# A change to a kernel

A Trainium2 kernel in raw Bass. Each change is traced through the code before it is run; then its result is given, and at the end why.

## The inputs

The reference program's inputs, by name, type and shape:

~~~text
r_dense: float32 [512, 128]
ids: int32 [512, 26]
tbl_0: float32 [1250, 128]
tbl_1: float32 [12500, 128]
tbl_2: float32 [125000, 128]
tbl_3: float32 [1000, 128]
tbl_4: float32 [1250, 128]
tbl_5: float32 [12500, 128]
tbl_6: float32 [1250, 128]
tbl_7: float32 [12500, 128]
tbl_8: float32 [1000, 128]
tbl_9: float32 [1000, 128]
tbl_10: float32 [12500, 128]
tbl_11: float32 [1000, 128]
tbl_12: float32 [12500, 128]
tbl_13: float32 [1000, 128]
tbl_14: float32 [1250, 128]
tbl_15: float32 [1250, 128]
tbl_16: float32 [1250, 128]
tbl_17: float32 [12500, 128]
tbl_18: float32 [1000, 128]
tbl_19: float32 [1250, 128]
tbl_20: float32 [12500, 128]
tbl_21: float32 [1250, 128]
tbl_22: float32 [1250, 128]
tbl_23: float32 [1250, 128]
tbl_24: float32 [12500, 128]
tbl_25: float32 [1250, 128]
W_top1: float32 [479, 512]
b_top1: float32 [512]
W_top2: float32 [512, 256]
b_top2: float32 [256]
W_top3: float32 [256, 1]
~~~

## The kernel

This version passes the check below. Parts that the changes do not touch are left out, as marked.

~~~python
import numpy as np
import concourse.bass as bass
from concourse import mybir
from contextlib import ExitStack
P = 128
B = 512
D = 128
TILES = B // P
ROWS = [1250, 12500, 125000, 1000, 1250, 12500, 1250, 12500, 1000, 1000, 12500, 1000, 12500,
        1000, 1250, 1250, 1250, 12500, 1000, 1250, 12500, 1250, 1250, 1250, 12500, 1250]
TABLES = len(ROWS)
FEATURES = TABLES + 1
HIDDEN1, HIDDEN2 = 512, 256
N1 = HIDDEN1 // P
SELECT_PARTS = 125
SELECTED_COUNT = 12
SELECTED = sorted((f for f in range(TABLES) if ROWS[f] <= 1250), key=lambda f: ROWS[f])[:SELECTED_COUNT]
GATHERED = [f for f in range(TABLES) if f not in SELECTED]
PLACES = [ROWS[f] // SELECT_PARTS for f in SELECTED]
MAX_PLACES = max(PLACES)
CHUNK0 = [sum(PLACES[:k]) for k in range(SELECTED_COUNT + 1)]
ROW0_AT = {n: at for at, n in enumerate(sorted(set(PLACES)))}
GROUP = 4
GROUPS = -(-len(GATHERED) // GROUP)
SLOTS = 32
SLOT_FEATURE = [f + 1 for f in GATHERED] + [f + 1 for f in SELECTED] + [0]
DENSE_SLOT = FEATURES - 1
SELECT_SLOT0 = len(GATHERED)
MOVING = FEATURES - 1
FOUR = P // SLOTS
BATCH = 8
BATCHES = P // (BATCH * FOUR)
TWO = 2
PAIR_COLUMNS = TWO * MOVING
GRAM_BANKS = 4
assert BATCH * PAIR_COLUMNS <= 512
HALF = SLOTS // 2
WIDE = MOVING - HALF + 1
NARROW = HALF - 1
TAIL_COLUMNS = HALF - WIDE
BIAS_AT = WIDE * SLOTS
PACKED = 3 * P
assert BIAS_AT < PACKED and TAIL_COLUMNS * (TAIL_COLUMNS + 1) // 2 <= HALF
def packed_at(j):
    if j >= HALF:
        return SLOTS * (j - HALF)
    if j > TAIL_COLUMNS:
        w = HALF - j
        return SLOTS * w + HALF + w
    return HALF + j * (j - 1) // 2
PAIR_CHUNKS = PACKED // P
DENSE_CHUNK = PAIR_CHUNKS
CHUNKS1 = PAIR_CHUNKS + 1
WARM_UP_PRODUCTS = 3, 2
ONEHOTS = 12
IDS_BUFFERS = 3
SPREAD_FIRST = 3
PART_BUFFERS = 3
AHEAD = 2
RAW_BUFFERS = 3
WEIGHT_LOADS = 3
W1_HALVES = 1, 0
WEIGHT_COLS = CHUNKS1 * HIDDEN1 // 2
LOADS = SELECTED_COUNT + WEIGHT_LOADS
EARLY = 2 * P
LATE_PARTS = 2
ROWS_BEHIND = 2
DIRECT = 2
PAIR_TILES = 2
LAST = TILES - 1
PAIRS = TILES // PAIR_TILES
SAMPLES = PAIR_TILES * P
BANKS1 = 2
BLOCKS = N1 // BANKS1
N2 = HIDDEN2 // P
assert BLOCKS * SAMPLES == 512 and N2 == 2
def raw_landed_at(n):
    return sum(32 if m < SELECTED_COUNT else 16 for m in range(n % RAW_BUFFERS, n + 1, RAW_BUFFERS))
def behind_pe(gather):
    return min(12 * gather // 5 - 12, CHUNK0[-1])
def late_places(part):
    return range(PLACES[-1] * part // LATE_PARTS, PLACES[-1] * (part + 1) // LATE_PARTS)
def schedule():
    order = [("keep_warm", WARM_UP_PRODUCTS[0])] + [("spread_ids", k) for k in range(SPREAD_FIRST)]
    order.append(("keep_warm", WARM_UP_PRODUCTS[1]))
    for k in range(SELECTED_COUNT):
        if k == 4:
            order.append(("dense_high", 0))
        order += [("select", k), ("rows", 1 if k >= ROWS_BEHIND else 0)]
    P0, P1, P2, P3 = ([("products", BATCHES * t + n) for n in range(BATCHES)] for t in range(TILES))
    row = ("rows", 1)
    order += [
        ("weights_in", 0), ("dense_low", 0),
        ("select_late", 0), P0[0], row, ("weights_in", 1),
        ("select_late", 1), P0[1], row,
        P0[2], P0[3], ("pack", 0), P1[0], row,
        P1[1], ("pack_act", 0), ("weights_in", 2), P1[2],
        P1[3], ("pack", 1), ("pairsT", 0),
        P2[0], ("pack_act", 1), row, P2[1], ("dense", 0), ("pairsT", 1),
        P2[2], row, ("layer1", 0), row,
        P2[3], ("pack", 2),
        P3[0], ("pack_act", 2), P3[1], ("dense", 1), ("pairsT", 2),
        P3[2], P3[3], ("pack", 3), ("pack_act", 3), ("layer2", 0),
        ("pairsT", 3), ("scores", 0), ("layer1", 1), ("layer2", 1), ("scores", 1),
    ]
    group = 0
    for step, n in order:
        if step == "rows":
            for group in range(group, group + n):
                yield step, group
            group += n > 0
        else:
            yield step, n
SCHEDULE = list(schedule())
assert [n for step, n in SCHEDULE if step == "rows"] == list(range(GROUPS * TILES))
def build(nc, idx, ids_by_table, dense_t, tables, w1, w2, b2, w3, out):
    fp32, fp32r, i32 = mybir.dt.float32, mybir.dt.float32r, mybir.dt.int32
    ALU, ACT = mybir.AluOpType, mybir.ActivationFunctionType
    with ExitStack() as ctx:
        def sb(name, shape, dt=fp32):
            return ctx.enter_context(nc.sbuf_tensor(name, shape, dt))
        def sem(name):
            return ctx.enter_context(nc.semaphore(name))
        idx_sb = sb("idx_sb", [P, TILES, TABLES], i32)
        ids_rel = sb("ids_rel", [P, IDS_BUFFERS, B])
        minus_row0 = sb("minus_row0", [P, len(ROW0_AT)])
# ... lines 127 to 129 left out
        table_h = sb("table_h", [P, PART_BUFFERS, MAX_PLACES, D], fp32r)
        table_l = sb("table_l", [P, PART_BUFFERS, MAX_PLACES, D], fp32r)
        onehot = sb("onehot", [P, ONEHOTS, B], fp32r)
# ... lines 133 to 139 left out
        ids_16_stored = nc.dram_tensor("ids_16_stored", (SELECTED_COUNT, B), mybir.dt.int16).ap()
        ids_all = sb("ids_all", [P, IDS_BUFFERS, B], mybir.dt.int16)
        ids_rows = sb("ids_rows", [SELECTED_COUNT, B], i32)
        ids_rows_r = sb("ids_rows_r", [P, B], fp32r)
        ones_at = sb("ones_at", [P, SELECTED_COUNT], fp32r)
# ... lines 145 to 150 left out
        w2_h, w2_l = (onehot[:, at:at + N1 // 2, :].rearrange("p c (u n) -> p (c u) n", n=HIDDEN2)
                      for at in (0, N1 // 2))
        h1T_h, h1T_l = (onehot[:, at:at + N1 // 2, :].rearrange("p c (u n) -> p (c u) n", n=SAMPLES)
                        for at in (N1, N1 + N1 // 2))
        b2_w3 = sb("b2_w3", [P, 2, N2])
        h2T = sb("h2T", [P, N2, SAMPLES])
        y_row = sb("y_row", [1, B])
        sums = ctx.enter_context(nc.psum_tensor("sums", [P, 2, 512], fp32))
        rowsT = ctx.enter_context(nc.psum_tensor("rowsT", [P, GROUP, P], fp32))
        mlpT = ctx.enter_context(nc.psum_tensor("mlpT", [P, 512], fp32))
        gram = ctx.enter_context(nc.psum_tensor("gram", [P, GRAM_BANKS, 512], fp32))
        idx_landed = sem("idx_landed")
        ids_rows_landed = sem("ids_rows_landed")
# ... lines 164 to 169 left out
        ids_spread = sem("ids_spread")
# ... lines 171 to 178 left out
        row0_ready = sem("row0_ready")
        ids_rel_done = sem("ids_rel_done")
# ... lines 181 to 183 left out
        load_low = sem("load_low")
        dense_copied = sem("dense_copied")
        dense_high = sem("dense_high")
        dense_low = sem("dense_low")
        onehot_built = sem("onehot_built")
        chunk_selected = sem("chunk_selected")
        late_selected = sem("late_selected")
        late_copied = sem("late_copied")
        selected_copied = sem("selected_copied")
        rows_turned = sem("rows_turned")
        rows_copied = sem("rows_copied")
        products_done = sem("products_done")
        low_quadrants_copied = sem("low_quadrants_copied")
        high_quadrants_copied = sem("high_quadrants_copied")
# ... lines 198 to 209 left out
        h2_by_dve = sem("h2_by_dve")
        y_summed = sem("y_summed")
        y_done = sem("y_done")
        stored = [sem(f"stored{t}") for t in range(PAIRS)]
        def slot_view(slot, samples=slice(0, B)):
            return featT[:, samples.start // P:samples.stop // P, :, :, slot].rearrange("p t g b -> p t b g")
        def by_sample(x):
            return x.rearrange("p (t b g) -> p t b g", b=FOUR, g=P // FOUR)
        def group_slots(m):
            return range(GROUP * (m % GROUPS), min(GROUP * (m % GROUPS) + GROUP, len(GATHERED)))
        def high_low(n):
            if n < SELECTED_COUNT:
                first = DIRECT if n == 0 else 0
                return [x[0:SELECT_PARTS, n % PART_BUFFERS, first:PLACES[n], :].rearrange("p r d -> p (r d)")
                        for x in (table_h, table_l)] + [SELECT_PARTS, first * D, PLACES[n] * D]
            n -= SELECTED_COUNT
            if n < 2:
                half = slice(W1_HALVES[n] * CHUNKS1 // 2, (W1_HALVES[n] + 1) * CHUNKS1 // 2)
                return [x[:, half, :].rearrange("p c n -> p (c n)") for x in (w1_h, w1_l)] + [P, 0, WEIGHT_COLS]
            return [x.rearrange("p c n -> p (c n)") for x in (w2_h, w2_l)] + [P, 0, N1 * HIDDEN2]
        def pairsT(t):
            bank = mlpT[:, 0:PACKED] if t < LAST else gram[:, 0, 0:PACKED]
            return bank.rearrange("p (c b) -> p c b", b=P)
        def pairs_of(x, t):
            return x[:, :, P * (t % PAIR_TILES):P * (t % PAIR_TILES + 1)]
        def hidden1(g):
            return [x[:, BLOCKS * g:BLOCKS * (g + 1), :].rearrange("p c b -> p (c b)") for x in (h1T_h, h1T_l)]
        def hidden2(o):
            return (rowsT[:, 0:SAMPLES // P, :].rearrange("p f b -> p (f b)"), mlpT[:, 0:SAMPLES])[o]
        score = rowsT[0:1, 0:SAMPLES // P, :].rearrange("p f b -> p (f b)")
        def table_parts(n, first=0, end=MAX_PLACES):
            cols = slice(first * D, min(end, PLACES[n]) * D)
            src = tables[SELECTED[n]].rearrange("(p r) d -> p (r d)", r=PLACES[n])
            return [(raw[lo:hi, n % RAW_BUFFERS, cols], src[lo:hi, cols]) for lo, hi in ((0, 112), (112, SELECT_PARTS))]
        block = ctx.enter_context(nc.Block())
        @block.sync
        def _(sp):
            sp.dma_start(ids_rows[:], ids_by_table).then_inc(ids_rows_landed, 16)
            for n in range(LOADS):
                buf = n % RAW_BUFFERS
                if n == AHEAD:
                    sp.wait_ge(ids_16_ready, 1)
                    sp.dma_start(ids_16_stored, ids_16[:]).then_inc(ids_16_out, 16)
                if SPREAD_FIRST <= n < SELECTED_COUNT:
                    if n == SPREAD_FIRST:
                        sp.wait_ge(ids_16_out, 16)
                    if n >= SPREAD_FIRST + IDS_BUFFERS:
                        sp.wait_ge(ids_rel_done, n - IDS_BUFFERS + 1)
                    sp.dma_start(ids_all[:, n % IDS_BUFFERS, :], ids_16_stored[n:n + 1, :].broadcast_to([P, B])
                                 ).then_inc(ids_landed[n % IDS_BUFFERS], 16)
                if n == 0:
                    for dst, src in table_parts(0, end=DIRECT):
                        sp.dma_start(dst, src).then_inc(first_places_landed, 16)
                    for dst, src in table_parts(0, first=DIRECT):
                        sp.dma_start(dst, src).then_inc(raw_landed[0], 16)
                    continue
                if n >= RAW_BUFFERS:
                    sp.wait_ge(load_low, n - RAW_BUFFERS + 1)
                if n == RAW_BUFFERS:
                    sp.wait_ge(chunk_selected, DIRECT)
                if n < SELECTED_COUNT:
                    for dst, src in table_parts(n):
                        sp.dma_start(dst, src).then_inc(raw_landed[buf], 16)
                elif n < SELECTED_COUNT + 2:
                    half = W1_HALVES[n - SELECTED_COUNT]
                    sp.dma_start(raw[:, buf, 0:WEIGHT_COLS], w1[:, WEIGHT_COLS * half:WEIGHT_COLS * (half + 1)]
                                 ).then_inc(raw_landed[buf], 16)
                else:
                    sp.dma_start(raw[:, buf, 0:N1 * HIDDEN2], w2).then_inc(raw_landed[buf], 16)
                if n == 3:
                    sp.dma_start(denseT[:], dense_t).then_inc(dense_landed, 16)
            for at, x in enumerate((b2, w3)):
                sp.dma_start(b2_w3[:, at, :], x.rearrange("o (c p) -> p (o c)", p=P), allow_slow_non_contiguous=True
                             ).then_inc(b2_w3_landed, 16)
            out_by_pair = out.rearrange("(t b) o -> t o b", b=SAMPLES)
            for n in range(PAIRS):
                sp.wait_ge(y_done, n + 1)
                sp.dma_start(out_by_pair[n], y_row[:, SAMPLES * n:SAMPLES * (n + 1)]).then_inc(stored[n], 16)
            for n in range(PAIRS):
                sp.wait_ge(stored[n], 16)
        @block.gpsimd
        def _(pool):
            nc.gpsimd.iota(partition[:], pattern=[[1, 1]], base=0, channel_multiplier=1,
                           allow_small_or_imprecise_dtypes=True).then_inc(partition_ready, 1)
            nc.gpsimd.memset(identity[:], 0.0).then_inc(identity_zeroed, 1)
            pool.wait_ge(identity_zeroed, 1)
            nc.gpsimd.affine_select(out=identity[:], in_=identity[:], compare_op=ALU.not_equal, fill=1.0, base=0,
                                    pattern=[[-1, P]], channel_multiplier=1).then_inc(identity_ready, 1)
            pool.wait_ge(idx_landed, 16)
            for t in range(TILES):
                for s, f in enumerate(GATHERED):
                    if t >= 1:
                        pool.wait_ge(rows_landed[s], 16 * t)
                    if t >= 2:
                        pool.wait_ge(rows_turned, GROUPS * (t - 2) + s // GROUP + 1)
                    chunks = behind_pe(len(GATHERED) * t + s)
                    if chunks > 0:
                        pool.wait_ge(chunk_selected, chunks)
                    pool.indirect_dma_start(
                        rows[:, t % 2, s, :], None, tables[f],
                        bass.IndirectOffsetOnAxis(ap=idx_sb[:, t, f:f + 1], axis=0)).then_inc(rows_landed[s], 16)
        def copy_batch(copy, n, quadrants):
            t, batch = divmod(n, BATCHES)
            for b in quadrants:
                rows_of_b = slice(SLOTS * b, SLOTS * (b + 1))
                blocks = gram[rows_of_b, n % GRAM_BANKS, 0:BATCH * PAIR_COLUMNS].rearrange(
                    "p (g k) -> p g k", k=PAIR_COLUMNS)
                src = blocks[:, :, MOVING * (b % TWO):MOVING * (b % TWO + 1)].rearrange("p g j -> p j g")
                last = copy(products[rows_of_b, t % 2, :, BATCH * batch:BATCH * (batch + 1)], src)
            return last
        def pack_narrow(copy, t, columns):
            for j in columns:
                last = copy(packed[:, t % 2, packed_at(j):packed_at(j) + j], narrow[:, j - 1, 0:j])
            return last
        @block.scalar
        def _(act):
            def load_in(n):
                high, _, parts, first, cols = high_low(n)
                act.wait_ge(raw_landed[n % RAW_BUFFERS], raw_landed_at(n))
                if PART_BUFFERS <= n < SELECTED_COUNT:
                    act.wait_ge(chunk_selected, CHUNK0[n - PART_BUFFERS + 1])
                elif n == LOADS - 1:
                    act.wait_ge(late_selected, PLACES[-1])
                nc.scalar.copy(high, raw[0:parts, n % RAW_BUFFERS, first:cols]).then_inc(load_high, 1)
            def ids_in(k):
                buf, at = k % IDS_BUFFERS, ROW0_AT[PLACES[k]]
                if k < SPREAD_FIRST:
                    act.wait_ge(ids_spread, k + 1)
                    ids = gram[0:SELECT_PARTS, k, :]
                else:
                    act.wait_ge(ids_landed[buf], 16 * len(range(SPREAD_FIRST + (k - SPREAD_FIRST) % IDS_BUFFERS, k + 1,
                                                                IDS_BUFFERS)))
                    ids = ids_all[0:SELECT_PARTS, buf, :]
                if k >= IDS_BUFFERS:
                    act.wait_ge(onehot_built, CHUNK0[k - IDS_BUFFERS + 1])
                nc.scalar.activation(ids_rel[0:SELECT_PARTS, buf, :], ids, ACT.Identity,
                                     bias=minus_row0[0:SELECT_PARTS, at:at + 1]).then_inc(ids_rel_done, 1)
            act.dma_start(idx_sb[:], idx.rearrange("p (t f) -> p t f", t=TILES)).then_inc(idx_landed, 16)
            act.wait_ge(partition_ready, 1)
            for places, at in ROW0_AT.items():
                nc.scalar.activation(minus_row0[:, at:at + 1], partition[:], ACT.Identity,
                                     scale=-float(places)).then_inc(row0_ready, 1)
            act.wait_ge(row0_ready, len(ROW0_AT))
            for k in range(AHEAD):
                ids_in(k)
                load_in(k)
            for step, n in SCHEDULE:
                if step == "select":
                    if n + AHEAD < SELECTED_COUNT:
                        ids_in(n + AHEAD)
                        load_in(n + AHEAD)
                    act.wait_ge(chunk_selected, CHUNK0[n + 1])
                    samples = slice(0, B if n < SELECTED_COUNT - 1 else EARLY)
                    nc.scalar.copy(slot_view(SELECT_SLOT0 + n, samples), by_sample(sums[:, n % 2, samples])
                                   ).then_inc(selected_copied, 1)
                elif step == "select_late" and n == LATE_PARTS - 1:
                    act.wait_ge(late_selected, PLACES[-1])
                    nc.scalar.copy(slot_view(SELECT_SLOT0 + SELECTED_COUNT - 1, slice(EARLY, B)),
                                   by_sample(sums[:, SELECTED_COUNT % 2, EARLY:B])).then_inc(late_copied, 1)
                elif step == "dense_high":
                    act.wait_ge(dense_landed, 16)
                    nc.scalar.copy(dense_h[:], denseT[:]).then_inc(dense_high, 1)
                    nc.scalar.copy(slot_view(DENSE_SLOT), by_sample(denseT[:])).then_inc(dense_copied, 1)
                elif step == "weights_in":
                    load_in(SELECTED_COUNT + n)
                elif step == "rows":
                    slots = group_slots(n)
                    act.wait_ge(rows_turned, n + 1)
                    dst = featT[:, n // GROUPS, :, :, slots[0]:slots[-1] + 1]
                    nc.scalar.copy(dst.rearrange("p g b f -> p f b g"),
                                   rowsT[:, 0:len(slots), :].rearrange("p f (b g) -> p f b g", b=FOUR)
                                   ).then_inc(rows_copied, 1)
                elif step == "products":
                    act.wait_ge(products_done, n + 1)
                    if n // BATCHES >= 2:
                        act.wait_ge(narrow_turned, n // BATCHES - 1)
                    copy_batch(nc.scalar.copy, n, (0, 1)).then_inc(low_quadrants_copied, 1)
                elif step == "pack_act":
                    act.wait_ge(narrow_turned, n + 1)
                    act.wait_ge(wide_turned, n + 1)
                    pack_narrow(nc.scalar.copy, n, range(2, HALF, 2)).then_inc(packed_by_act, 1)
                elif step == "pairsT":
                    if n >= PAIR_TILES:
                        act.wait_ge(h1_summed, BANKS1 * (n // PAIR_TILES))
                    act.wait_ge(pairs_turned, n + 1)
                    nc.scalar.copy(pairs_of(pairs_h, n), pairsT(n)).then_inc(pairs_high, 1)
                elif step == "layer1":
                    for g in range(BANKS1):
                        act.wait_ge(h1_summed, BANKS1 * n + g + 1)
                        if n >= 1:
                            act.wait_ge(h2_summed, N2 * n)
                        nc.scalar.activation(hidden1(g)[0], sums[:, g, :], ACT.Relu).then_inc(h1_high, 1)
                elif step == "layer2":
                    if n == 0:
                        act.wait_ge(b2_w3_landed, 32)
                    else:
                        act.wait_ge(y_summed, n)
                    act.wait_ge(h2_summed, N2 * n + 1)
                    nc.scalar.activation(h2T[:, 0, :], hidden2(0), ACT.Relu, bias=b2_w3[:, 0, 0:1]).then_inc(h2_by_act, 1)
                elif step == "scores":
                    act.wait_ge(y_summed, n + 1)
                    nc.scalar.copy(y_row[:, SAMPLES * n:SAMPLES * (n + 1)], score).then_inc(y_done, 1)
        @block.vector
        def _(dve):
            def load_in(n):
                high, low, parts, first, cols = high_low(n)
                if PART_BUFFERS <= n < SELECTED_COUNT:
                    dve.wait_ge(chunk_selected, CHUNK0[n - PART_BUFFERS + 1])
                elif n == LOADS - 1:
                    dve.wait_ge(late_selected, PLACES[-1])
                dve.wait_ge(load_high, n + 1)
                nc.vector.tensor_tensor(low, raw[0:parts, n % RAW_BUFFERS, first:cols], high.bitcast(fp32),
                                        ALU.subtract).then_inc(load_low, 1)
            def build_onehots(k, places):
                for c in places:
                    n = CHUNK0[k] + c
                    if n >= ONEHOTS:
                        dve.wait_ge(chunk_selected, n - ONEHOTS + 1)
                    nc.vector.tensor_scalar(onehot[0:SELECT_PARTS, n % ONEHOTS, :],
                                            ids_rel[0:SELECT_PARTS, k % IDS_BUFFERS, :], float(c), None,
                                            ALU.is_equal).then_inc(onehot_built, 1)
            nc.vector.memset(packed[:, :, BIAS_AT:], 0.0).then_inc(packed_set, 1)
            dve.wait_ge(packed_set, 1)
            nc.vector.memset(packed[:, :, BIAS_AT:BIAS_AT + 1], 1.0).then_inc(packed_set, 1)
            nc.vector.memset(ids_rows_r[:].bitcast(fp32), 0.0).then_inc(ids_rows_zeroed, 1)
            dve.wait_ge(identity_ready, 1)
            nc.vector.tensor_copy(ones_at[:], identity[:, 0:SELECTED_COUNT]).then_inc(ones_ready, 1)
            dve.wait_ge(ids_rows_zeroed, 1)
            dve.wait_ge(ids_rows_landed, 16)
            nc.vector.tensor_copy(ids_rows_r[0:SELECTED_COUNT, :], ids_rows[:]).then_inc(ids_rows_ready, 1)
            nc.vector.tensor_copy(ids_16[:], ids_rows[:]).then_inc(ids_16_ready, 1)
            for step, n in SCHEDULE:
                if step == "select":
                    dve.wait_ge(ids_rel_done, n + 1)
                    middle = PLACES[n] // 2
                    build_onehots(n, range(middle))
                    if n == 0:
                        load_in(0)
                        build_onehots(n, range(middle, PLACES[n]))
                    if n + 1 < SELECTED_COUNT:
                        load_in(n + 1)
                    if n >= 1:
                        build_onehots(n, range(middle, PLACES[n]))
                    if n == SELECTED_COUNT - 1:
                        nc.vector.memset(featT[:].rearrange("p t g b s -> p (t g b) s")[:, :, FEATURES:SLOTS], 0.0
                                         ).then_inc(padding_set, 1)
                elif step == "dense_low":
                    dve.wait_ge(dense_high, 1)
                    nc.vector.tensor_tensor(dense_l[:], denseT[:], dense_h[:].bitcast(fp32),
                                            ALU.subtract).then_inc(dense_low, 1)
                elif step == "weights_in":
                    load_in(SELECTED_COUNT + n)
                elif step == "products":
                    dve.wait_ge(products_done, n + 1)
                    if n // BATCHES >= 2:
                        dve.wait_ge(narrow_turned, n // BATCHES - 1)
                    copy_batch(nc.vector.tensor_copy, n, (2, 3)).then_inc(high_quadrants_copied, 1)
                elif step == "pack":
                    dve.wait_ge(low_quadrants_copied, BATCHES * (n + 1))
                    dve.wait_ge(high_quadrants_copied, BATCHES * (n + 1))
                    if n >= 2:
                        dve.wait_ge(pairs_turned, n - 1)
                    nc.vector.transpose(packed[:, n % 2, 0:BIAS_AT],
                                        products[:, n % 2, HALF - 1:, :].rearrange("p j g -> p (j g)")
                                        ).then_inc(wide_turned, 1)
                    if n >= 1:
                        dve.wait_ge(packed_by_act, n)
                        dve.wait_ge(packed_by_dve, n)
                    nc.vector.transpose(narrow[:].rearrange("p j i -> p (j i)"),
                                        products[:, n % 2, 0:HALF - 1, :].rearrange("p j g -> p (j g)")
                                        ).then_inc(narrow_turned, 1)
                    dve.wait_ge(wide_turned, n + 1)
                    dve.wait_ge(narrow_turned, n + 1)
                    pack_narrow(nc.vector.tensor_copy, n, range(1, HALF, 2)).then_inc(packed_by_dve, 1)
# ... lines 484 to 487 left out
                elif step == "layer1":
                    for g in range(BANKS1):
                        high, low = hidden1(g)
                        dve.wait_ge(h1_high, BANKS1 * n + g + 1)
                        nc.vector.scalar_tensor_tensor(low, sums[:, g, :], 0.0, high.bitcast(fp32),
                                                       ALU.max, ALU.subtract).then_inc(h1_low, 1)
                elif step == "layer2":
                    if n == 0:
                        dve.wait_ge(b2_w3_landed, 32)
                    else:
                        dve.wait_ge(y_summed, n)
                    dve.wait_ge(h2_summed, N2 * n + 2)
                    nc.vector.tensor_scalar(h2T[:, 1, :], hidden2(1), b2_w3[:, 0, 1:2], 0.0, ALU.add, ALU.max
                                            ).then_inc(h2_by_dve, 1)
        @block.tensor
        def _(pe):
            def layer1_block(u):
                return sums[:, u // BLOCKS, SAMPLES * (u % BLOCKS):SAMPLES * (u % BLOCKS + 1)]
            groups_turned = layers2_done = pairs_begun = 0
            for step, n in SCHEDULE:
                if step == "keep_warm":
                    pe.wait_ge(identity_ready, 1)
                    for _ in range(n):
                        nc.tensor.matmul(rowsT[:, 0, :], identity[:], identity[:], start=True, stop=True)
                elif step == "spread_ids":
                    if n == 0:
                        pe.wait_ge(ones_ready, 1)
                        pe.wait_ge(ids_rows_ready, 1)
                    nc.tensor.matmul(gram[:, n, :], ones_at[:, n:n + 1].broadcast_to([P, P]),
                                     ids_rows_r[:], start=True, stop=True).then_inc(ids_spread, 1)
                elif step == "select":
                    if n >= 1:
                        pe.wait_ge(load_low, n + 1)
                    if n >= 2:
                        pe.wait_ge(selected_copied, n - 1)
                    for c in range(PLACES[n]):
                        m = CHUNK0[n] + c
                        samples = slice(0, B if n < SELECTED_COUNT - 1 else EARLY)
                        dst, hot = sums[:, n % 2, samples], onehot[0:SELECT_PARTS, m % ONEHOTS, samples]
                        if m == 0:
                            pe.wait_ge(first_places_landed, 32)
                        if m == DIRECT:
                            pe.wait_ge(load_low, 1)
                        pe.wait_ge(onehot_built, m + 1)
                        if m < DIRECT:
                            nc.tensor.matmul(dst, raw[0:SELECT_PARTS, 0, D * c:D * (c + 1)], hot.bitcast(fp32),
                                             start=(c == 0), stop=False).then_inc(chunk_selected, 1)
                        else:
                            nc.tensor.matmul(dst, table_h[0:SELECT_PARTS, n % PART_BUFFERS, c, :], hot,
                                             start=(c == 0), stop=False)
                            nc.tensor.matmul(dst, table_l[0:SELECT_PARTS, n % PART_BUFFERS, c, :], hot,
                                             start=False, stop=(c == PLACES[n] - 1)).then_inc(chunk_selected, 1)
                elif step == "select_late":
                    if n == 0:
                        pe.wait_ge(selected_copied, SELECTED_COUNT - 1)
                    for c in late_places(n):
                        hot = onehot[0:SELECT_PARTS, (CHUNK0[-2] + c) % ONEHOTS, EARLY:B]
                        dst = sums[:, SELECTED_COUNT % 2, EARLY:B]
                        for part in (table_h, table_l):
                            last = nc.tensor.matmul(
                                dst, part[0:SELECT_PARTS, (SELECTED_COUNT - 1) % PART_BUFFERS, c, :], hot,
                                start=(c == 0 and part is table_h), stop=(c == PLACES[-1] - 1 and part is table_l))
                        last.then_inc(late_selected, 1)
                elif step == "rows":
                    t = n // GROUPS
                    if n == 0:
                        pe.wait_ge(identity_ready, 1)
                    else:
                        pe.wait_ge(rows_copied, n)
                    for i, s in enumerate(group_slots(n)):
                        pe.wait_ge(rows_landed[s], 16 * (t + 1))
                        last = nc.tensor.transpose(rowsT[:, i, :], rows[:, t % 2, s, :], identity[:])
                    last.then_inc(rows_turned, 1)
                    groups_turned = n + 1
                elif step == "products":
                    t, batch = divmod(n, BATCHES)
                    if n == 0:
                        pe.wait_ge(selected_copied, SELECTED_COUNT)
                        pe.wait_ge(dense_copied, 1)
                        pe.wait_ge(padding_set, 1)
                        pe.wait_ge(ids_rel_done, SELECTED_COUNT)
                    if n == BATCHES * EARLY // P:
                        pe.wait_ge(late_copied, 1)
                    if batch == 0:
                        pe.wait_ge(rows_copied, GROUPS * (t + 1))
                    if n >= GRAM_BANKS:
                        pe.wait_ge(low_quadrants_copied, n - GRAM_BANKS + 1)
                        pe.wait_ge(high_quadrants_copied, n - GRAM_BANKS + 1)
                    for m in range(BATCH):
                        for half in range(FOUR // TWO):
# ... lines 578 to 580 left out
                            last = nc.tensor.matmul(
                                dst.rearrange("p (b j) -> p b j", b=TWO),
                                two.rearrange("p b s -> p (b s)"), two[:, :, 1:FEATURES], start=True, stop=True)
                    last.then_inc(products_done, 1)
                elif step == "dense":
                    if n == 0:
                        pe.wait_ge(dense_low, 1)
                        pe.wait_ge(late_copied, 1)
                        pe.wait_ge(load_low, SELECTED_COUNT + 1)
                    else:
                        pe.wait_ge(h1_low, BANKS1 * n)
                    d_h, d_l = (x[:, SAMPLES * n:SAMPLES * (n + 1)] for x in (dense_h, dense_l))
                    for u in range(N1):
                        w_h, w_l = (x[:, DENSE_CHUNK, P * u:P * (u + 1)] for x in (w1_h, w1_l))
# ... lines 595 to 597 left out
                elif step == "pairsT":
# ... lines 599 to 604 left out
                    if layers2_done >= 1 and n < LAST:
                        pe.wait_ge(h2_by_dve, layers2_done)
                    for c in range(PAIR_CHUNKS):
                        last = nc.tensor.transpose(pairsT(n)[:, c, :], packed[:, n % 2, P * c:P * (c + 1)], identity[:])
                    last.then_inc(pairs_turned, 1)
                    pairs_begun = n + 1
                elif step == "layer1":
# ... lines 612 to 628 left out
                elif step == "layer2":
# ... lines 630 to 632 left out
                    else:
                        pe.wait_ge(y_done, n)
                    pe.wait_ge(pairs_low, pairs_begun)
                    for g in range(BANKS1):
                        units = range(BLOCKS * g, BLOCKS * (g + 1))
                        for o in range(N2):
# ... lines 639 to 643 left out
                            if g == BANKS1 - 1:
                                pe.wait_ge(h1_low, BANKS1 * (n + 1))
                                for u in range(N1):
                                    last = nc.tensor.matmul(hidden2(o), w2_h[:, u, P * o:P * (o + 1)], h1T_l[:, u, :],
                                                            start=False, stop=(u == N1 - 1))
                                last.then_inc(h2_summed, 1)
                    layers2_done = n + 1
                elif step == "scores":
                    if n == 0:
                        pe.wait_ge(b2_w3_landed, 32)
                    pe.wait_ge(h2_by_act, n + 1)
                    nc.tensor.matmul(score, b2_w3[:, 1, 0:1], h2T[:, 0, :], start=True, stop=False)
                    pe.wait_ge(h2_by_dve, n + 1)
                    nc.tensor.matmul(score, b2_w3[:, 1, 1:2], h2T[:, 1, :], start=False, stop=True
                                     ).then_inc(y_summed, 1)
def pair_row(a, b):
    return a * (FEATURES - 1) - a * (a - 1) // 2 + (b - a - 1)
def arrange_w1(w, b):
    arranged = np.zeros((CHUNKS1 * P, HIDDEN1), w.dtype)
    for j in range(1, FEATURES):
        for i in range(j):
            arranged[packed_at(j) + i] = w[pair_row(*sorted((SLOT_FEATURE[i], SLOT_FEATURE[j])))]
    arranged[BIAS_AT] = b
    arranged[DENSE_CHUNK * P:] = w[FEATURES * (FEATURES - 1) // 2:]
    return arranged.reshape(CHUNKS1, P, HIDDEN1).transpose(1, 0, 2).reshape(P, CHUNKS1 * HIDDEN1)
def kernel(**inputs):
# ... lines 670 to 685 left out
    aps = {name: nc.dram_tensor(name, a.shape, mybir.dt.from_np(a.dtype), kind="ExternalInput").ap()
           for name, a in host.items()}
    out = nc.dram_tensor("y_out", (B, 1), mybir.dt.float32, kind="ExternalOutput").ap()
# ... lines 689 to 692 left out
~~~

## The check

Each version is built for the chip and then run in the instruction-level simulator with its race detector on. The run must end, and the outputs must be finite and agree with the reference within bounds. A version can fail by a data race, a semaphore race, a deadlock, NaN or inf, wrong values, a read of memory that it has not written, or a refusal by the build. The simulator fills memory that was never written with NaN and refuses most reads of bytes that still belong to an earlier tile.

## Change 1, to the kernel above

~~~diff
--- before.py
+++ after.py
@@ -51,7 +51,8 @@
 PAIR_CHUNKS = PACKED // P
 DENSE_CHUNK = PAIR_CHUNKS
 CHUNKS1 = PAIR_CHUNKS + 1
-WARM_UP_PRODUCTS = 3, 2
+WARM_UP_PRODUCTS = 3
+HEAD = 2
 ONEHOTS = 12
 IDS_BUFFERS = 3
 SPREAD_FIRST = 3
@@ -62,10 +63,9 @@
 W1_HALVES = 1, 0
 WEIGHT_COLS = CHUNKS1 * HIDDEN1 // 2
 LOADS = SELECTED_COUNT + WEIGHT_LOADS
-EARLY = 2 * P
-LATE_PARTS = 2
+ACT_SAMPLES = 2 * P
 ROWS_BEHIND = 2
-DIRECT = 2
+DIRECT = 3
 PAIR_TILES = 2
 LAST = TILES - 1
 PAIRS = TILES // PAIR_TILES
@@ -78,11 +78,8 @@
     return sum(32 if m < SELECTED_COUNT else 16 for m in range(n % RAW_BUFFERS, n + 1, RAW_BUFFERS))
 def behind_pe(gather):
     return min(12 * gather // 5 - 12, CHUNK0[-1])
-def late_places(part):
-    return range(PLACES[-1] * part // LATE_PARTS, PLACES[-1] * (part + 1) // LATE_PARTS)
 def schedule():
-    order = [("keep_warm", WARM_UP_PRODUCTS[0])] + [("spread_ids", k) for k in range(SPREAD_FIRST)]
-    order.append(("keep_warm", WARM_UP_PRODUCTS[1]))
+    order = [("keep_warm", WARM_UP_PRODUCTS)] + [("spread_ids", k) for k in range(SPREAD_FIRST)]
     for k in range(SELECTED_COUNT):
         if k == 4:
             order.append(("dense_high", 0))
@@ -90,11 +87,9 @@
     P0, P1, P2, P3 = ([("products", BATCHES * t + n) for n in range(BATCHES)] for t in range(TILES))
     row = ("rows", 1)
     order += [
-        ("weights_in", 0), ("dense_low", 0),
-        ("select_late", 0), P0[0], row, ("weights_in", 1),
-        ("select_late", 1), P0[1], row,
-        P0[2], P0[3], ("pack", 0), P1[0], row,
-        P1[1], ("pack_act", 0), ("weights_in", 2), P1[2],
+        P0[0], ("weights_in", 0), ("dense_low", 0), row, P0[1], ("weights_in", 1), P0[2], row,
+        P0[3], ("pack", 0), P1[0], P1[1], row,
+        ("pack_act", 0), ("weights_in", 2), P1[2],
         P1[3], ("pack", 1), ("pairsT", 0),
         P2[0], ("pack_act", 1), row, P2[1], ("dense", 0), ("pairsT", 1),
         P2[2], row, ("layer1", 0), row,
@@ -154,7 +149,8 @@
                         for at in (N1, N1 + N1 // 2))
         b2_w3 = sb("b2_w3", [P, 2, N2])
         h2T = sb("h2T", [P, N2, SAMPLES])
-        y_row = sb("y_row", [1, B])
+        y_row = sb("y_row", [1, SAMPLES])
+        y_col = sb("y_col", [P, PAIR_TILES])
         sums = ctx.enter_context(nc.psum_tensor("sums", [P, 2, 512], fp32))
         rowsT = ctx.enter_context(nc.psum_tensor("rowsT", [P, GROUP, P], fp32))
         mlpT = ctx.enter_context(nc.psum_tensor("mlpT", [P, 512], fp32))
@@ -187,8 +183,7 @@
         dense_low = sem("dense_low")
         onehot_built = sem("onehot_built")
         chunk_selected = sem("chunk_selected")
-        late_selected = sem("late_selected")
-        late_copied = sem("late_copied")
+        last_copied_by_dve = sem("last_copied_by_dve")
         selected_copied = sem("selected_copied")
         rows_turned = sem("rows_turned")
         rows_copied = sem("rows_copied")
@@ -237,6 +232,7 @@
         def hidden2(o):
             return (rowsT[:, 0:SAMPLES // P, :].rearrange("p f b -> p (f b)"), mlpT[:, 0:SAMPLES])[o]
         score = rowsT[0:1, 0:SAMPLES // P, :].rearrange("p f b -> p (f b)")
+        score_col = rowsT[:, 0, 0:PAIR_TILES]
         def table_parts(n, first=0, end=MAX_PLACES):
             cols = slice(first * D, min(end, PLACES[n]) * D)
             src = tables[SELECTED[n]].rearrange("(p r) d -> p (r d)", r=PLACES[n])
@@ -281,10 +277,11 @@
             for at, x in enumerate((b2, w3)):
                 sp.dma_start(b2_w3[:, at, :], x.rearrange("o (c p) -> p (o c)", p=P), allow_slow_non_contiguous=True
                              ).then_inc(b2_w3_landed, 16)
-            out_by_pair = out.rearrange("(t b) o -> t o b", b=SAMPLES)
-            for n in range(PAIRS):
-                sp.wait_ge(y_done, n + 1)
-                sp.dma_start(out_by_pair[n], y_row[:, SAMPLES * n:SAMPLES * (n + 1)]).then_inc(stored[n], 16)
+            sp.wait_ge(y_done, 1)
+            sp.dma_start(out[0:SAMPLES, :].rearrange("(t p) o -> p (t o)", p=P), y_col[:],
+                         allow_slow_non_contiguous=True).then_inc(stored[0], 16)
+            sp.wait_ge(y_done, 2)
+            sp.dma_start(out[SAMPLES:B, :].rearrange("b o -> o b"), y_row[:]).then_inc(stored[1], 16)
             for n in range(PAIRS):
                 sp.wait_ge(stored[n], 16)
         @block.gpsimd
@@ -329,7 +326,7 @@
                 if PART_BUFFERS <= n < SELECTED_COUNT:
                     act.wait_ge(chunk_selected, CHUNK0[n - PART_BUFFERS + 1])
                 elif n == LOADS - 1:
-                    act.wait_ge(late_selected, PLACES[-1])
+                    act.wait_ge(chunk_selected, CHUNK0[-1])
                 nc.scalar.copy(high, raw[0:parts, n % RAW_BUFFERS, first:cols]).then_inc(load_high, 1)
             def ids_in(k):
                 buf, at = k % IDS_BUFFERS, ROW0_AT[PLACES[k]]
@@ -359,13 +356,9 @@
                         ids_in(n + AHEAD)
                         load_in(n + AHEAD)
                     act.wait_ge(chunk_selected, CHUNK0[n + 1])
-                    samples = slice(0, B if n < SELECTED_COUNT - 1 else EARLY)
+                    samples = slice(0, B if n < SELECTED_COUNT - 1 else ACT_SAMPLES)
                     nc.scalar.copy(slot_view(SELECT_SLOT0 + n, samples), by_sample(sums[:, n % 2, samples])
                                    ).then_inc(selected_copied, 1)
-                elif step == "select_late" and n == LATE_PARTS - 1:
-                    act.wait_ge(late_selected, PLACES[-1])
-                    nc.scalar.copy(slot_view(SELECT_SLOT0 + SELECTED_COUNT - 1, slice(EARLY, B)),
-                                   by_sample(sums[:, SELECTED_COUNT % 2, EARLY:B])).then_inc(late_copied, 1)
                 elif step == "dense_high":
                     act.wait_ge(dense_landed, 16)
                     nc.scalar.copy(dense_h[:], denseT[:]).then_inc(dense_high, 1)
@@ -408,7 +401,7 @@
                     nc.scalar.activation(h2T[:, 0, :], hidden2(0), ACT.Relu, bias=b2_w3[:, 0, 0:1]).then_inc(h2_by_act, 1)
                 elif step == "scores":
                     act.wait_ge(y_summed, n + 1)
-                    nc.scalar.copy(y_row[:, SAMPLES * n:SAMPLES * (n + 1)], score).then_inc(y_done, 1)
+                    nc.scalar.copy(*((y_col[:], score_col) if n == 0 else (y_row[:], score))).then_inc(y_done, 1)
         @block.vector
         def _(dve):
             def load_in(n):
@@ -416,7 +409,7 @@
                 if PART_BUFFERS <= n < SELECTED_COUNT:
                     dve.wait_ge(chunk_selected, CHUNK0[n - PART_BUFFERS + 1])
                 elif n == LOADS - 1:
-                    dve.wait_ge(late_selected, PLACES[-1])
+                    dve.wait_ge(chunk_selected, CHUNK0[-1])
                 dve.wait_ge(load_high, n + 1)
                 nc.vector.tensor_tensor(low, raw[0:parts, n % RAW_BUFFERS, first:cols], high.bitcast(fp32),
                                         ALU.subtract).then_inc(load_low, 1)
@@ -440,9 +433,17 @@
             nc.vector.tensor_copy(ids_16[:], ids_rows[:]).then_inc(ids_16_ready, 1)
             for step, n in SCHEDULE:
                 if step == "select":
+                    if n == 0:
+                        dve.wait_ge(ids_spread, 1)
+                        dve.wait_ge(row0_ready, len(ROW0_AT))
+                        at = ROW0_AT[PLACES[0]]
+                        for c in range(HEAD):
+                            nc.vector.tensor_scalar(onehot[0:SELECT_PARTS, c, :], gram[0:SELECT_PARTS, 0, :],
+                                                    minus_row0[0:SELECT_PARTS, at:at + 1], float(c), ALU.add,
+                                                    ALU.is_equal).then_inc(onehot_built, 1)
                     dve.wait_ge(ids_rel_done, n + 1)
                     middle = PLACES[n] // 2
-                    build_onehots(n, range(middle))
+                    build_onehots(n, range(HEAD if n == 0 else 0, middle))
                     if n == 0:
                         load_in(0)
                         build_onehots(n, range(middle, PLACES[n]))
@@ -453,6 +454,10 @@
                     if n == SELECTED_COUNT - 1:
                         nc.vector.memset(featT[:].rearrange("p t g b s -> p (t g b) s")[:, :, FEATURES:SLOTS], 0.0
                                          ).then_inc(padding_set, 1)
+                        dve.wait_ge(chunk_selected, CHUNK0[-1])
+                        samples = slice(ACT_SAMPLES, B)
+                        nc.vector.tensor_copy(slot_view(SELECT_SLOT0 + n, samples), by_sample(sums[:, n % 2, samples])
+                                              ).then_inc(last_copied_by_dve, 1)
                 elif step == "dense_low":
                     dve.wait_ge(dense_high, 1)
                     nc.vector.tensor_tensor(dense_l[:], denseT[:], dense_h[:].bitcast(fp32),
@@ -522,8 +527,7 @@
                         pe.wait_ge(selected_copied, n - 1)
                     for c in range(PLACES[n]):
                         m = CHUNK0[n] + c
-                        samples = slice(0, B if n < SELECTED_COUNT - 1 else EARLY)
-                        dst, hot = sums[:, n % 2, samples], onehot[0:SELECT_PARTS, m % ONEHOTS, samples]
+                        dst, hot = sums[:, n % 2, :], onehot[0:SELECT_PARTS, m % ONEHOTS, :]
                         if m == 0:
                             pe.wait_ge(first_places_landed, 32)
                         if m == DIRECT:
@@ -537,17 +541,6 @@
                                              start=(c == 0), stop=False)
                             nc.tensor.matmul(dst, table_l[0:SELECT_PARTS, n % PART_BUFFERS, c, :], hot,
                                              start=False, stop=(c == PLACES[n] - 1)).then_inc(chunk_selected, 1)
-                elif step == "select_late":
-                    if n == 0:
-                        pe.wait_ge(selected_copied, SELECTED_COUNT - 1)
-                    for c in late_places(n):
-                        hot = onehot[0:SELECT_PARTS, (CHUNK0[-2] + c) % ONEHOTS, EARLY:B]
-                        dst = sums[:, SELECTED_COUNT % 2, EARLY:B]
-                        for part in (table_h, table_l):
-                            last = nc.tensor.matmul(
-                                dst, part[0:SELECT_PARTS, (SELECTED_COUNT - 1) % PART_BUFFERS, c, :], hot,
-                                start=(c == 0 and part is table_h), stop=(c == PLACES[-1] - 1 and part is table_l))
-                        last.then_inc(late_selected, 1)
                 elif step == "rows":
                     t = n // GROUPS
                     if n == 0:
@@ -566,8 +559,8 @@
                         pe.wait_ge(dense_copied, 1)
                         pe.wait_ge(padding_set, 1)
                         pe.wait_ge(ids_rel_done, SELECTED_COUNT)
-                    if n == BATCHES * EARLY // P:
-                        pe.wait_ge(late_copied, 1)
+                    if n == BATCHES * ACT_SAMPLES // P:
+                        pe.wait_ge(last_copied_by_dve, 1)
                     if batch == 0:
                         pe.wait_ge(rows_copied, GROUPS * (t + 1))
                     if n >= GRAM_BANKS:
@@ -585,7 +578,8 @@
                 elif step == "dense":
                     if n == 0:
                         pe.wait_ge(dense_low, 1)
-                        pe.wait_ge(late_copied, 1)
+                        pe.wait_ge(selected_copied, SELECTED_COUNT)
+                        pe.wait_ge(last_copied_by_dve, 1)
                         pe.wait_ge(load_low, SELECTED_COUNT + 1)
                     else:
                         pe.wait_ge(h1_low, BANKS1 * n)
@@ -652,10 +646,19 @@
                     if n == 0:
                         pe.wait_ge(b2_w3_landed, 32)
                     pe.wait_ge(h2_by_act, n + 1)
-                    nc.tensor.matmul(score, b2_w3[:, 1, 0:1], h2T[:, 0, :], start=True, stop=False)
-                    pe.wait_ge(h2_by_dve, n + 1)
-                    nc.tensor.matmul(score, b2_w3[:, 1, 1:2], h2T[:, 1, :], start=False, stop=True
-                                     ).then_inc(y_summed, 1)
+                    if n == 0:
+                        pe.wait_ge(h2_by_dve, 1)
+                        for o in range(N2):
+                            for t in range(PAIR_TILES):
+                                last = nc.tensor.matmul(score_col[:, t:t + 1], h2T[:, o, P * t:P * (t + 1)],
+                                                        b2_w3[:, 1, o:o + 1], start=(o == 0 and t == 0),
+                                                        stop=(o == N2 - 1 and t == PAIR_TILES - 1))
+                        last.then_inc(y_summed, 1)
+                    else:
+                        nc.tensor.matmul(score, b2_w3[:, 1, 0:1], h2T[:, 0, :], start=True, stop=False)
+                        pe.wait_ge(h2_by_dve, n + 1)
+                        nc.tensor.matmul(score, b2_w3[:, 1, 1:2], h2T[:, 1, :], start=False, stop=True
+                                         ).then_inc(y_summed, 1)
 def pair_row(a, b):
     return a * (FEATURES - 1) - a * (a - 1) // 2 + (b - a - 1)
 def arrange_w1(w, b):
~~~

### Trace

1. Hunks in order.
- Constants: `WARM_UP_PRODUCTS` scalar, `HEAD = 2`, `ACT_SAMPLES = 256` replaces `EARLY`, `DIRECT` 2 to 3.
- `late_places` and the second keep_warm go; `select_late` leaves the schedule, later steps are reordered.
- `y_row` shrinks to [1, 256]; new `y_col` [128, 2]; semaphore `last_copied_by_dve` replaces `late_selected`, `late_copied`.
- `score_col = rowsT[:, 0, 0:2]`; SP stores `y_col`, then `y_row`.
- ACT: `load_in(14)` waits on `chunk_selected`; last select copy covers samples 0:256; scores copy picks `y_col` or `y_row`.
- DVE: same `load_in` wait; two head one-hots built from `gram` bank 0; copy of `sums[:, 1, 256:512]`.
- PE: select writes all 512 samples; `select_late` removed; waits renamed; scores 0 becomes four one-column matmuls.

2. Numbers. Six tables have 1000 rows (8 places), then six of 1250 (10 places). `CHUNK0` = 0, 8, ..., 48, 58, ..., 108. `ROW0_AT` = {8: 0, 10: 1}. 14 tables are gathered, `GROUPS` = 4, so 16 row groups are needed. The select loop yields 10 (k = 2..11). The new tail has three `row` in its first two lines and three later: 16, so the assert holds. `products` 4 needs `rows_copied >= 8` and `products` 8 needs 12. Groups 10 and 11 precede P0[3], so `rows_copied` is 12 well before `products` 8; group 12 follows P1[1]. `products` 12 needs 16: groups 13, 14, 15 come before P3[0]. These counts are all reachable.

3. Head one-hots: who touches `gram` bank 0 at the start? `gram` is [128, 4, 512] fp32, so index 0 is one 2 KiB bank. PE writes it in `spread_ids` 0 and increments `ids_spread` to 1.
ACT reads it in `ids_in(0)`: `act.wait_ge(ids_spread, k + 1)`, then an activation on `gram[0:SELECT_PARTS, k, :]`, after `act.wait_ge(row0_ready, len(ROW0_AT))`.
DVE now reads `gram[0:SELECT_PARTS, 0, :]` twice after `dve.wait_ge(ids_spread, 1)` and `dve.wait_ge(row0_ready, 2)`.
Both readers are released by the same two events. Does a line order them against each other? `dve.wait_ge(ids_rel_done, n + 1)` stands after the two head instructions. ACT's `onehot_built` wait applies only for `k >= IDS_BUFFERS`. Neither engine waits for the other. The Trainium skill, page "PSUM — Partial Sum Buffer", states that two engines on one bank and quadrant at once raise a collision error, a ScalarE read against a VectorE read included. Partitions 0 to 124 span all four quadrants on both sides. This is an unordered pair of accesses to one bank.

4. The operands of the head instruction: one PSUM tensor input, an fp32 pointer scalar from SBUF written by ACT under `row0_ready`, an immediate, fp32r output in `onehot` slots 0 and 1. The result (id − 8·p == c) equals what `ids_rel` plus `is_equal` gave. `onehot_built` counts 1, 2, then `range(2, 4)` gives 3, 4, then 5..8; the order matches PE's `onehot_built >= m + 1`. The later overwrite of `gram` bank 0 by `products` 0 follows PE's wait on `onehot_built >= 108`, which DVE increments after the head reads.

5. `DIRECT = 3`. SP loads columns 0:384 of table 0 under `first_places_landed` (two DMAs, 32) and the rest under `raw_landed[0]`. `high_low(0)` covers places 3..7; PE uses `raw` for m = 0, 1, 2 and waits `load_low >= 1` at m = 3. SP's refill of `raw` buffer 0 at n = 3 waits `chunk_selected >= 3`. DVE's `load_in(0)` comes after one-hots 0..3 and needs only `load_high >= 1`, so no cycle forms.

6. Last selected table, n = 11: who reads `sums` bank 1? PE accumulates chunks 98..107 into `sums[:, 1, :]`, all 512 columns; `chunk_selected` ends at 108.
ACT: `act.wait_ge(chunk_selected, CHUNK0[n + 1])` = 108, then copies `sums[:, 1, 0:256]`.
DVE: `dve.wait_ge(chunk_selected, CHUNK0[-1])` = 108, then copies `sums[:, 1, 256:512]`.
`n % 2` is 1 for both, so both halves lie in the same bank, on all 128 partitions. Before the change the late half went to bank `SELECTED_COUNT % 2` = 0 and ACT alone read it. Is there an ordering? ACT's copy increments `selected_copied`, which DVE never waits on; DVE's copy increments `last_copied_by_dve`, on which only PE waits. The same page of the Trainium skill says the collision holds whether the two engines touch the same bytes or disjoint columns of the bank. One increment releases both copies together: a second bank conflict, and the likelier to overlap in time.

7. The destinations of those two copies are slot 25 of `featT`, tiles 0..1 and 2..3, disjoint. `products` 0 waits `selected_copied >= 12`; `products` 8 (tile 2) waits `last_copied_by_dve >= 1`. `dense` 0, the next writer of `sums`, now waits on both, which covers the write-after-read.

8. Removed `select_late` waits. `late_selected` guarded the overwrite of `onehot` by `w2_h`, `w2_l` in `load_in(14)`; the last one-hot read is now chunk 107, and `chunk_selected >= 108` covers it on both engines. `late_copied` is replaced as in step 7. PE's `selected_copied >= 11` guarded only the removed writes to bank 0.

9. Reordering. ACT runs `products` 0 before `weights_in` 0: it waits `products_done >= 1`, which needs `padding_set`, set on DVE before the new wait. `weights_in` 2 (load 14) reuses `raw` buffer 2 after `load_low >= 12`, reached during select. `dense` 0 needs `load_low >= 13`, given by `weights_in` 0. No wait points backward.

10. Scores 0. Four matmuls of shape [128, 128] by [128, 1] write columns 0, 1, 0, 1 of the `rowsT` bank. Only the first has `start=True`; it clears the bank's bits, the second overwrites column 1, and the o = 1 pair accumulates. That is the first idiom on the PSUM page, with disjoint columns. `hidden2(0)` shares the bank; `h2_by_act >= 1` orders ACT's read first. ACT copies after `y_summed >= 1`; `layer2` 1 waits `y_done >= 1`. Column t, partition p is sample 128·t + p, matching `(t p) o -> p (t o)`. The PE waits in `layer2` 0 and `pairsT` are partly left out. Whether the builder accepts a one-column fp32 moving operand, the Trainium skill does not say.

11. Weighing. Counts, values and write-after-read edges close. Two pairs of ScalarE and VectorE reads of one PSUM bank stay unordered on every schedule: `gram` bank 0 at the start (step 3) and `sums` bank 1 after chunk 107 (step 6). The first is met earliest. The remaining doubt is whether the detector reports a read against a read; the forecast is that it flags the bank conflict as a data race.

Verdict before the run: it fails with a data race (chance of passing: 27 in 100).

### Result

The version failed with a data race.

~~~text
PsumBankConflict: PSUM bank conflict (core 0): DVE READ(gram) and the earlier Activation READ(gram) both use PSUM bank 4, partitions 0-31, and nothing orders them: the earlier instruction is Activation instruction #4 and engine DVE is only synchronized with Activation instructions through #3.
Prior Instruction I-427 : ACT Activation wait:S[ids_spread]>=1 out=[dt.float32@ids_rel_set:[[1536, 125], [1, 512]]] in=[dt.float32@gram_set:[[2048, 125], [1, 512]], dt.float32@minus_row0_set:[[2, 125], [1, 1]], 1, 0] func=ActivationFunctionType.Identity  update:S[ids_rel_done]++1
Current Instruction I-694 : DVE TensorScalarPtr wait:S[row0_ready]>=2 out=[dt.float32r@onehot_set:[[6144, 125], [1, 512]]] in=[dt.float32@gram_set:[[2048, 125], [1, 512]], dt.float32@minus_row0_set:[[2, 125], [1, 1]], 0] op0=AluOpType.add reverse0=False op1=AluOpType.is_equal reverse1=False apply_transpose=False is_tensor_scalar_addr=False is_scalar_tensor_tensor=False is_tensor_tensor_scan=False negate_second_output=False  update:S[onehot_built]++1
~~~

## Trying a fix

Step 3 found it: the DVE READ is the head `tensor_scalar`, the Activation READ is `ids_in(0)`, and bank 4 is `gram` index 0. `row0_ready` orders only the ACT writes before that activation. `sums` bank 1 in step 6 has the same slip; each pair needs one wait.

~~~diff
--- before.py
+++ after.py
@@ -333,4 +333,6 @@
                 if k < SPREAD_FIRST:
                     act.wait_ge(ids_spread, k + 1)
+                    if k == 0:
+                        act.wait_ge(onehot_built, HEAD)
                     ids = gram[0:SELECT_PARTS, k, :]
                 else:
@@ -456,4 +458,5 @@
                                          ).then_inc(padding_set, 1)
                         dve.wait_ge(chunk_selected, CHUNK0[-1])
+                        dve.wait_ge(selected_copied, SELECTED_COUNT)
                         samples = slice(ACT_SAMPLES, B)
                         nc.vector.tensor_copy(slot_view(SELECT_SLOT0 + n, samples), by_sample(sums[:, n % 2, samples])
~~~

ACT now reads `gram` bank 0 after both head reads, whose waits ACT has already met, so no cycle forms. The third `onehot_built` increment follows `ids_rel_done >= 1`, hence the new wait. DVE reads `sums` bank 1 after ACT's twelfth `selected_copied`; all one-hots and the padding precede that wait. The risks left are the one-column score matmuls, the new stores, and a reordered step that touches memory declared in left-out lines. A pass is likely. Chance of passing: 85 in 100.

The patched version passed the check.

The run confirms that the patched version builds and passes; it was not run on a chip. The patch cures the fault and keeps both head one-hots and the split last copy. It gives up the overlap of ACT's and DVE's reads in both places. DVE's kept wait on `chunk_selected` is now implied by `selected_copied >= 12`. For the `sums` pair, ACT's last select copy could instead wait on `last_copied_by_dve`, in place of DVE's new wait; that order was not run. The `sums` hunk was not tested alone.

## Why change 1 failed

The rule is in the Trainium skill, page "PSUM — Partial Sum Buffer": two engines may not use one bank and quadrant at once, read against read included. Before the change ACT alone read the ids in `gram`, and DVE took them from `ids_rel` in SBUF after `ids_rel_done`. ACT alone also read both halves of the last table's `sums`.

The two reads can collide on a chip when they overlap in time: that page reports status 1004 and mostly wrong data for colliding readers.

The trace in hindsight. The forecast was right. Step 3 decided it. The result settles the doubt of step 11: the detector reports a read against a read. The patched version keeps the scores matmuls, so the one-column operand of step 10 builds. The reading of step 6 agrees with the same rule, though no run printed here reports that conflict, and "the likelier to overlap in time" was a guess. Step 10 left the partly omitted waits of `layer2` 0 and `pairsT` unchecked.

To carry over. When a change lets a second engine use a PSUM bank, even only to read it, check that semaphores order the two engines' accesses against each other, or that they use different banks or quadrants. A shared wait on the producing matmul does not order them, and disjoint columns do not separate them.
